# Expert feed-forward stage re-tiled: 256-row units, four to a chunk in two pairs, with an on-chip copy building the side-by-side rows

A Trainium2 kernel in raw Bass, reviewed for correctness before it was run.

## The reference

~~~python
import numpy as np
import jax
import jax.numpy as jnp
def _softmax(x, axis=-1):
    return jax.nn.softmax(x, axis=axis)
def _gelu(x):
    return jax.nn.gelu(x, approximate=True)
def _silu(x):
    return jax.nn.silu(x)
def _sigmoid(x):
    return jax.nn.sigmoid(x)
def _layernorm(x, axis=-1, eps=1e-05):
    m = jnp.mean(x, axis=axis, keepdims=True)
    v = jnp.var(x, axis=axis, keepdims=True)
    return (x - m) / jnp.sqrt(v + eps)
def _scatter_add(tgt, idx, src, axis=0):
    return tgt.at[idx].add(src)
def _segment_sum(src, seg, n):
    return jax.ops.segment_sum(src, seg, n)
kernel_name = 'mk_vit_tower_postln_d1_tok_img256_r4_6442ec'
def setup_inputs(seed: int=0):
    np.random.seed(seed)
    _w = jnp.asarray
    def _rec_inputs():
        import jax
        import jax.numpy as jnp
        _rk = jax.random.key(seed)
        x = -0.000395706 + 0.999959 * jax.random.normal(jax.random.fold_in(_rk, 1), (32, 1, 224, 224), jnp.float32)
        return x
    x = _rec_inputs()
    def _L0_tok_setup():
        import jax, jax.numpy as jnp
        import numpy as np
        IMAGE_SIZE = 224
        PATCH_SIZE = 7
        EMBED_DIM = 64
        NUM_PATCHES = (IMAGE_SIZE // PATCH_SIZE) ** 2
        PATCH_DIM = PATCH_SIZE ** 2
        key = jax.random.key(seed)
        kx, kw, kb, kp = jax.random.split(key, 4)
        x = jax.random.normal(kx, (64, 1, IMAGE_SIZE, IMAGE_SIZE), dtype=jnp.float32)
        bound = 1.0 / np.sqrt(PATCH_DIM)
        W = jax.random.uniform(kw, (EMBED_DIM, PATCH_DIM), minval=-bound, maxval=bound, dtype=jnp.float32)
        b = jax.random.uniform(kb, (EMBED_DIM,), minval=-bound, maxval=bound, dtype=jnp.float32)
        pos = jax.random.uniform(kp, (1, NUM_PATCHES, EMBED_DIM), dtype=jnp.float32)
        return {'x': x, 'W': W, 'b': b, 'pos': pos}
    _L0_tok_all = _L0_tok_setup()
    _L0_tok_in = {k: v for k, v in _L0_tok_all.items() if k in ('W', 'b', 'pos')}
    del _L0_tok_all
    def _L0_attn_setup():
        import jax, jax.numpy as jnp
        import numpy as np
        import math
        B, S, D = (4, 1024, 64)
        key = jax.random.key(seed)
        ks = jax.random.split(key, 9)
        s = 1.0 / math.sqrt(D)
        return {'src': jax.random.normal(ks[0], (B, S, D), dtype=jnp.float32), 'Wq': jax.random.normal(ks[1], (D, D), dtype=jnp.float32) * s, 'bq': jax.random.normal(ks[2], (D,), dtype=jnp.float32) * s, 'Wk': jax.random.normal(ks[3], (D, D), dtype=jnp.float32) * s, 'bk': jax.random.normal(ks[4], (D,), dtype=jnp.float32) * s, 'Wv': jax.random.normal(ks[5], (D, D), dtype=jnp.float32) * s, 'bv': jax.random.normal(ks[6], (D,), dtype=jnp.float32) * s, 'Wo': jax.random.normal(ks[7], (D, D), dtype=jnp.float32) * s, 'bo': jax.random.normal(ks[8], (D,), dtype=jnp.float32) * s}
    _L0_attn_all = _L0_attn_setup()
    _L0_attn_in = {k: v for k, v in _L0_attn_all.items() if k in ('Wq', 'bq', 'Wk', 'bk', 'Wv', 'bv', 'Wo', 'bo')}
    del _L0_attn_all
    def _L0_ffn_setup():
        import math
        import jax, jax.numpy as jnp
        import numpy as np
        CAPACITY_FACTOR = 1.25
        key = jax.random.key(seed)
        ks = jax.random.split(key, 5)
        B, L, D, F, E = (8, 2048, 64, 256, 8)
        h = jax.random.normal(ks[0], (B, L, D), dtype=jnp.float32)
        gate_w = jax.random.normal(ks[1], (D, E), dtype=jnp.float32) * 0.02
        gate_b = jnp.zeros((E,), dtype=jnp.float32)
        w1 = jax.random.normal(ks[2], (E, D, F), dtype=jnp.float32) * (1.0 / math.sqrt(D))
        b1 = jnp.zeros((E, F), dtype=jnp.float32)
        w2 = jax.random.normal(ks[3], (E, F, D), dtype=jnp.float32) * (1.0 / math.sqrt(F))
        b2 = jnp.zeros((E, D), dtype=jnp.float32)
        return {'h': h, 'gate_w': gate_w, 'gate_b': gate_b, 'w1': w1, 'b1': b1, 'w2': w2, 'b2': b2}
    _L0_ffn_all = _L0_ffn_setup()
    _L0_ffn_in = {k: v for k, v in _L0_ffn_all.items() if k in ('gate_w', 'gate_b', 'w1', 'b1', 'w2', 'b2')}
    del _L0_ffn_all
    return {'x': x, 'L0_tok_W': _L0_tok_in['W'], 'L0_tok_b': _L0_tok_in['b'], 'L0_tok_pos': _L0_tok_in['pos'], 'L0_attn_Wq': _L0_attn_in['Wq'], 'L0_attn_bq': _L0_attn_in['bq'], 'L0_attn_Wk': _L0_attn_in['Wk'], 'L0_attn_bk': _L0_attn_in['bk'], 'L0_attn_Wv': _L0_attn_in['Wv'], 'L0_attn_bv': _L0_attn_in['bv'], 'L0_attn_Wo': _L0_attn_in['Wo'], 'L0_attn_bo': _L0_attn_in['bo'], 'L0_ffn_gate_w': _L0_ffn_in['gate_w'], 'L0_ffn_gate_b': _L0_ffn_in['gate_b'], 'L0_ffn_w1': _L0_ffn_in['w1'], 'L0_ffn_b1': _L0_ffn_in['b1'], 'L0_ffn_w2': _L0_ffn_in['w2'], 'L0_ffn_b2': _L0_ffn_in['b2']}
def reference(x, L0_tok_W, L0_tok_b, L0_tok_pos, L0_attn_Wq, L0_attn_bq, L0_attn_Wk, L0_attn_bk, L0_attn_Wv, L0_attn_bv, L0_attn_Wo, L0_attn_bo, L0_ffn_gate_w, L0_ffn_gate_b, L0_ffn_w1, L0_ffn_b1, L0_ffn_w2, L0_ffn_b2):
    import jax
    import jax.numpy as jnp
    def _L0_tok_ref(x, W, b, pos):
        import jax, jax.numpy as jnp
        import numpy as np
        IMAGE_SIZE = 224
        PATCH_SIZE = 7
        EMBED_DIM = 64
        NUM_PATCHES = (IMAGE_SIZE // PATCH_SIZE) ** 2
        PATCH_DIM = PATCH_SIZE ** 2
        B = x.shape[0]
        p = PATCH_SIZE
        n = IMAGE_SIZE // p
        patches = x.reshape(B, n, p, n, p).transpose(0, 1, 3, 2, 4).reshape(B, n * n, p * p)
        out = jnp.einsum('bnd,ed->bne', patches, W) + b + pos
        return out
    def _L0_attn_ref(src, Wq, bq, Wk, bk, Wv, bv, Wo, bo):
        import jax, jax.numpy as jnp
        import numpy as np
        import math
        B, S, D = (4, 1024, 64)
        q = src @ Wq.T + bq
        k = src @ Wk.T + bk
        v = src @ Wv.T + bv
        row_mask = (q[:, :, 0] != 0) & (k[:, :, 0] != 0)
        mask = row_mask[:, :, None]
        scale = 1.0 / math.sqrt(D)
        scores = jnp.einsum('bid,bjd->bij', q, k) * scale
        scores = jnp.where(mask, scores, jnp.float32(-1000000000.0))
        prob = jax.nn.softmax(scores, axis=-1)
        prob = jnp.where(mask, prob, 0.0)
        out = jnp.einsum('bij,bjd->bid', prob, v)
        return out @ Wo.T + bo
    def _L0_ffn_ref(h, gate_w, gate_b, w1, b1, w2, b2):
        import math
        import jax, jax.numpy as jnp
        import numpy as np
        CAPACITY_FACTOR = 1.25
        B, L, D = h.shape
        E = gate_w.shape[1]
        T = B * L
        C = max(1, math.ceil(CAPACITY_FACTOR * T / E))
        x = h.reshape(T, D)
        logits = x @ gate_w + gate_b
        probs = jax.nn.softmax(logits, axis=-1)
        idx = jnp.argmax(probs, axis=-1)
        prb = jnp.take_along_axis(probs, idx[:, None], axis=1)[:, 0]
        one_hot = jax.nn.one_hot(idx, E, dtype=jnp.float32)
        pos = (jnp.cumsum(one_hot, axis=0) * one_hot).sum(-1).astype(jnp.int32) - 1
        kept = pos < C
        pos_safe = jnp.where(kept, pos, C)
        buf = jnp.zeros((E, C, D), dtype=h.dtype).at[idx, pos_safe].set(x, mode='drop')
        hmid = jax.nn.relu(jnp.einsum('ecd,edf->ecf', buf, w1) + b1[:, None, :])
        ybuf = jnp.einsum('ecf,efd->ecd', hmid, w2) + b2[:, None, :]
        pos_g = jnp.minimum(pos, C - 1)
        y_tok = ybuf[idx, pos_g] * (prb * kept)[:, None]
        y = y_tok.reshape(B, L, D)
        y = jnp.nan_to_num(y, nan=0.0, posinf=10000.0, neginf=-10000.0)
        return y
    h = _L0_tok_ref(x, L0_tok_W, L0_tok_b, L0_tok_pos)
    h = _layernorm(h + _L0_attn_ref(h, L0_attn_Wq, L0_attn_bq, L0_attn_Wk, L0_attn_bk, L0_attn_Wv, L0_attn_bv, L0_attn_Wo, L0_attn_bo), axis=-1)
    h = _layernorm(h + _L0_ffn_ref(h, L0_ffn_gate_w, L0_ffn_gate_b, L0_ffn_w1, L0_ffn_b1, L0_ffn_w2, L0_ffn_b2), axis=-1)
    return h
_drawn_inputs = setup_inputs
def setup_inputs(seed=0):
    import zlib
    import numpy as np
    out = dict(_drawn_inputs(seed))
    spreads = {'L0_ffn_gate_b': (0.0, 0.1), 'L0_ffn_b1': (0.0, 0.8), 'L0_ffn_b2': (0.0, 0.8)}
    factors = {'L0_attn_bq': 4.446, 'L0_attn_bk': 8.0}
    for name, (base, spread) in spreads.items():
        noise = np.random.default_rng([zlib.crc32(name.encode()), seed]).standard_normal(out[name].shape)
        drawn = base * np.exp(spread * noise) if base else spread * noise
        out[name] = jnp.asarray(drawn.astype(out[name].dtype))
    for name, factor in factors.items():
        out[name] = (out[name] * factor).astype(out[name].dtype)
    return out
~~~

## The kernel before

This version passed the check below.

Parts that the change does not touch are left out, as marked.

~~~python
from contextlib import ExitStack
import numpy as np
import concourse.bass as bass
from concourse import mybir
F32 = mybir.dt.float32
F32R = mybir.dt.float32r
BF16 = mybir.dt.bfloat16
U32 = mybir.dt.uint32
ALU = mybir.AluOpType
ACT = mybir.ActivationFunctionType
AX = mybir.AxisListType
NB = 32
S = 1024
D = 64
PATCH = 49
P = 128
NT = S // P
T = NB * S
E = 8
FF = 256
CAP = -(-5 * T // (4 * E))
EPS = 1e-5
FAR = float(1 << 20)
FMAX = 3.4028235e38
ROW = D + 2
KTOK = D + 1 + PATCH
KA = D + 1
CG = D + E
GH = CG + 2
GP = D - 1 + GH
GT = CG + 1
HALF = 512
HB = FF // P
W1C = FF + 1
W2C = HB * D + HB
UNIT = 512
UT = UNIT // P
CHR = 2 * UNIT
REGION = T + UNIT
DUMMY = E * REGION
SLOTS = DUMMY + UNIT
BIG = float(1 << 19)
PACK = 1 << 19
NC = (NB * S // UNIT + E) // 2
HOST = [*range(8, NB + 1)]
INSIDE = len(HOST)
def image_of(c):
    if c < INSIDE:
        return (HOST[c] - 3) // 2 * 2
    for n in (NB - 4, NB - 2):
        if c < n - 3:
            return n
    return NB - 1
IMAGE = [image_of(c) for c in range(NC)]
TABLES = sorted(set(IMAGE))
TAKEN = [2 * IMAGE.count(n) for n in TABLES]
STARTS = [sum(TAKEN[:i]) for i in range(len(TABLES))]
UNITS = sum(TAKEN)
LEFT = max(TAKEN)
LAST = IMAGE.index(NB - 1)
NBUF = 3
NOUT = 4
WIDE = (P, P, 1, E, E, NT, E, E * E, LEFT, E, E + 1)
DEEP = (KTOK, D, D, D, E, 1, KA)
def build(nc, x, posT, wqk, wide, deep, w1, w2, out):
    slots = nc.dram_tensor("slots", (SLOTS, ROW), F32, kind="Internal").ap()
    with ExitStack() as ctx:
        def sb(name, shape, dt=F32):
            return ctx.enter_context(nc.sbuf_tensor(name, shape, dt))
        def ps(name, shape):
            return ctx.enter_context(nc.psum_tensor(name, shape, F32))
        def sem(name):
            return ctx.enter_context(nc.semaphore(name))
        def views(tile, widths):
            at, parts = 0, []
            for w in widths:
                parts.append(tile[:, at:at + w])
                at += w
            return parts
        c_wide = sb("c_wide", [P, sum(WIDE)])
        c_deep = sb("c_deep", [D, sum(DEEP)])
        (c_id, c_strict, c_sum, c_desc, c_slot0, c_tok, c_gb, c_tri, c_unit, c_base,
         c_next) = views(c_wide, WIDE)
        w_t, c_centre, w_v, w_oT, w_g, w_bv, w_bl = views(c_deep, DEEP)
# ... lines 85 to 143 left out
        idx = sb("idx", [P, 2, NT], U32)
        rows = sb("rows", [P, 2, NT, ROW])
        t_cnt = sb("t_cnt", [P, E], U32)
        t_f = sb("t_f", [P, E], U32)
# ... lines 148 to 155 left out
        t_rb = sb("t_rb", [P, LEFT])
        t_m = sb("t_m", [P, E])
        t_l = sb("t_l", [P, E])
        t_x = sb("t_x", [P, E])
        t_up = sb("t_up", [P, E], U32)
        t_s = sb("t_s", [P, E + 1])
        t_ex = sb("t_ex", [P, LEFT])
        t_rc = sb("t_rc", [P, LEFT])
        tab = sb("tab", [P, UNITS], U32)
        b_w1 = sb("b_w1", [P, NBUF, W1C])
        b_w2 = sb("b_w2", [P, NBUF, 2, W2C])
        b_in = sb("b_in", [P, NBUF, 2, UT, ROW])
        b_x = sb("b_x", [P, NBUF, UT, 2 * D])
        b_xT = sb("b_xT", [P, UNIT])
        b_h = sb("b_h", [P, HB, 2, UNIT])
        b_yT = sb("b_yT", [P, UNIT])
        b_eps = sb("b_eps", [P, 1])
        b_p = sb("b_p", [P, NT, D])
        b_fin = sb("b_fin", [P, NT, D], mybir.dt.uint8)
        b_pos = sb("b_pos", [P, NT, D])
        b_neg = sb("b_neg", [P, NT, D])
        b_n = sb("b_n", [P, NT, D])
        b_u = sb("b_u", [P, NT, D])
        b_mu = sb("b_mu", [P, NT])
        b_mm = sb("b_mm", [P, NT])
# ... lines 181 to 184 left out
        b_rs = sb("b_rs", [P, NT])
        b_o = sb("b_o", [P, NOUT, NT, D])
        b_ix = sb("b_ix", [P, NOUT, NT], U32)
        p_misc = ps("p_misc", [P, 2, HALF])
        p_sm = ps("p_sm", [P, 2, HALF])
        p_st = ps("p_st", [P, 2, HALF])
        p_u = ps("p_u", [P, 2, HALF])
        def flat(t):
            return t[:, :, :].rearrange("p a b -> p (a b)")
        def tiles(t, w):
            return t[:, :, 0:4 * w].rearrange("p a (t c) -> p a t c", c=w)
        def four(ap):
            return ap.rearrange("p (a t) c -> p a t c", a=2)
        def per_token(ap, n):
            return ap.unsqueeze(2).broadcast_to([P, NT, n])
        def per_column_e(ap, n):
            return ap.unsqueeze(1).broadcast_to([P, n, E])
        def per_column(ap, n):
            return ap.unsqueeze(1).broadcast_to([P, NT, n])
        def unit_rows(at):
            return slots[bass.ds(at, UNIT), :].rearrange("(p j) w -> p j w", j=UT)
        out_rows = out.rearrange("b s d -> (b s) d")
        turned = tiles(p_misc, GT)
        p_pos = p_sm[:, 1, 0:NT * E].rearrange("p (j e) -> p j e", e=E)
        p_cnt = p_sm[:, 1, NT * E:NT * E + E]
        def banks(c):
            if c < INSIDE:
                return p_misc[:, 0, :], (p_misc, p_misc), p_misc[:, 0, :]
            return p_st[:, 0, :], (p_misc, p_u), p_sm[:, 0, :]
        def back_place(c):
            return p_misc[:, 1, :] if c < INSIDE and HOST[c] < NB else p_st[:, 1, :]
        def turned_back(c):
            return back_place(c).rearrange("p (j u d) -> p u j d", j=UT, d=D)
        w_loaded = sem("w_loaded")
        x_loaded = [sem(f"x_loaded{i}") for i in range(2)]
        spread_qk = [sem(f"spread_qk{i}") for i in range(3)]
        spread_r = [sem(f"spread_r{i}") for i in range(2)]
        free_stored = sem("free_stored")
        table_step = sem("table_step")
        table_ready = sem("table_ready")
        scattered = [sem(f"scattered{i}") for i in range(2)]
        const_set = sem("const_set")
# ... lines 227 to 251 left out
        vs_ready = sem("vs_ready")
        rstd_ready = sem("rstd_ready")
        gap_ready = sem("gap_ready")
        ex_ready = sem("ex_ready")
        oh_ready = sem("oh_ready")
        pos_done = sem("pos_done")
        pos_read = sem("pos_read")
        prob_ready = sem("prob_ready")
        c_loaded = [sem(f"c_loaded{i}") for i in range(NBUF)]
        b_t_done = sem("b_t_done")
        b_xT_ready = sem("b_xT_ready")
        b_h_done = sem("b_h_done")
        b_relu = sem("b_relu")
        b_y_done = sem("b_y_done")
        b_yT_ready = sem("b_yT_ready")
        b_back_done = sem("b_back_done")
        b_p_ready = sem("b_p_ready")
        b_clip_ready = sem("b_clip_ready")
        b_n_ready = sem("b_n_ready")
# ... lines 271 to 279 left out
        b_o_ready = sem("b_o_ready")
        b_scattered = [sem(f"b_scattered{i}") for i in range(NOUT)]
        set_link = sem("set_link")
        pool_step = sem("pool_step")
        POOL_SET = 2
        GS = 13
        NW = 5
        def of_parity(n, p, per):
            return (per // 2) * n + per - (per // 2) * p
        def run_windows(step, rounds):
# ... lines 290 to 292 left out
            rounds(zip(order[2:], order[1:], order))
        def chunk_of(b):
            return HOST.index(b) if b in HOST else None
        def max_place(n, j):
# ... lines 297 to 308 left out
        def _(sp):
            for dst, src in ((c_deep[:, :], deep), (w_qk[:, :], wqk), (c_wide[:, :], wide),
                             (xt[0:D, 0, :], posT), (xt[0:D, 1, :], posT)):
                sp.dma_start(dst, src).then_inc(w_loaded, 16)
            for p in range(2):
                sp.dma_start(xt[KA:KTOK, p, :], x[p, :, :]).then_inc(x_loaded[p], 16)
            sp.dma_start(xr[KA:KTOK, :], x[1, :, :]).then_inc(raw_loaded, 16)
            def store_free_rows():
                sp.wait_ge(pool_set, POOL_SET)
                for e in range(E + 1):
                    sp.dma_start(unit_rows(e * REGION), free[:, :, :]).then_inc(free_stored, 16)
            def load_patches(n, p):
                sp.wait_ge(v_done, 2 * n - 2)
                sp.wait_ge(w_loaded, 16 * NW)
                sp.dma_start(xt[KA:KTOK, p, :], x[n, :, :]).then_inc(x_loaded[p], 16)
            def load_chunk(c):
                r = c % NBUF
                sp.wait_ge(table_ready, TABLES.index(IMAGE[c]) + 1)
                at, e = [], []
                for u in range(2):
                    named = sp.value_load(tab[0:1, 2 * c + u:2 * c + u + 1], min_val=0,
                                          max_val=PACK * (E - 1) + DUMMY)
                    at.append((named & (PACK - 1)).with_bounds(min_val=0, max_val=DUMMY))
                    e.append((named >> 19).with_bounds(min_val=0, max_val=E - 1))
                if c == 0:
                    sp.wait_ge(free_stored, 16 * (E + 1))
                for p in range(2):
                    sp.wait_ge(scattered[p], 16 * NT * ((IMAGE[c] + 2 - p) // 2))
                if c >= NBUF:
                    sp.wait_ge(b_u_ready, c - NBUF + 1)
                    sp.wait_ge(b_yT_ready, c - NBUF + 1)
                for u in range(2):
                    sp.dma_start(b_x[:, r, :, u * D:(u + 1) * D], unit_rows(at[u])[:, :, 0:D])\
                        .then_inc(c_loaded[r], 16)
                    sp.dma_start(b_in[:, r, u, :, :], unit_rows(at[u])).then_inc(c_loaded[r], 16)
                    sp.dma_start(b_w1[u * D:(u + 1) * D, r, :], w1[bass.ds(e[u], 1), :, :].rearrange("a k f -> (a k) f"))\
                        .then_inc(c_loaded[r], 16)
                    sp.dma_start(b_w2[:, r, u, :], w2[bass.ds(e[u], 1), :, :].rearrange("a k f -> (a k) f"))\
                        .then_inc(c_loaded[r], 16)
            def step(b, c, third, has):
                par, tri = c % 2, (c + 2) % 3
                if b == 2:
                    store_free_rows()
                if has(2):
                    made, used = sp.lower_val(b + 3), sp.lower_val(NT * b)
                    sp.wait_ge(hi_ready, made)
                    sp.wait_ge(lo_ready, made)
                    if has(-1):
                        sp.wait_ge(st_done, used)
                    for dst, src in ((mQ[tri][0:D, :], hi[par][0:D, :]), (mQ[tri][D:P, :], hi[par][0:D, :]),
                                     (sK[tri][0:D, :], hi[par][D:P, :]), (sK[tri][D:P, :], lo[par][D:P, :])):
                        sp.dma_start(dst.bitcast(F32), src.bitcast(F32)).then_inc(spread_qk[tri], 16)
                if has(4):
                    sp.wait_ge(xl_ready, b + 4)
                    sp.wait_ge(w_loaded, 16 * NW)
                    sp.dma_start(xr[KA:KTOK, :], x[b + 4, :, :]).then_inc(raw_loaded, 16)
                if chunk_of(b + 1) is not None:
                    load_chunk(chunk_of(b + 1))
                if has(3) and has(0):
                    load_patches(b + 3, 1 - par)
                if has(2):
                    if has(0):
                        sp.wait_ge(st_done, NT * b + NT)
                    for dst, src in ((mR[par][0:D, :], lo[par][0:D, :]), (sR[par][0:D, :], hi[par][D:P, :])):
                        sp.dma_start(dst.bitcast(F32), src.bitcast(F32)).then_inc(spread_r[par], 16)
                if has(3) and has(1) and not has(0):
                    load_patches(b + 3, 1 - par)
            def rounds(alone):
                for c in range(INSIDE, NC):
                    load_chunk(c)
            run_windows(step, rounds)
            for r in range(NOUT):
                sp.wait_ge(b_scattered[r], 16 * NT * NC // NOUT)
        @block.tensor
        def _(pe):
            pe.wait_ge(w_loaded, 16 * NW)
            pe.wait_ge(setup_v, 1)
            pe.matmul(p_misc[0:D, 0, 0:D], w_v[:, :], w_oTp[:, :], start=True, stop=True)
            pe.matmul(p_misc[0:D, 1, 0:E], c_centre[:, :], w_g[:, :], start=True, stop=True)
            pe.matmul(p_sm[0:D, 0, 0:1], w_oTp[:, :], w_bv[:, :], start=True, stop=True)\
                .then_inc(setup_p, 1)
            pe.wait_ge(setup_v, 2)
            pe.matmul(p_st[0:KA, 0, 0:CG], w_bl[:, :], w_cg[:, :], start=True, stop=True)
            pe.matmul(p_st[:, 1, 0:CG], w_lj[:, :], w_cg[:, :], start=True, stop=True)\
                .then_inc(setup_p, 1)
            pe.matmul(p_u[0:KTOK, 0, 0:2 * D], w_e[:, :], w_qk[:, :], start=True, stop=True)
            pe.wait_ge(setup_v, 3)
            pe.matmul(p_u[0:KTOK, 1, 0:GP], w_e[:, :], w_all[:, :], start=True, stop=True)\
                .then_inc(setup_p, 1)
            pe.wait_ge(setup_v, 4)
            def qk_product(n, p):
# ... lines 400 to 402 left out
                after(pe, v_ready, 2 * n - 2)
                if chunk_of(n - 3) is not None:
                    pe.wait_ge(b_yT_ready, chunk_of(n - 3) + 1)
                for w, part in ((w_qkh, xh), (w_qkh, xl), (w_qkl, xh)):
                    for a in range(2):
                        last = pe.matmul(p_misc[:, a, :], w[:, :], part[0:KTOK, a * HALF:(a + 1) * HALF],
                                         start=(w is w_qkh and part is xh), stop=(w is w_qkl))
                last.then_inc(qk_done, 1)
            def project(n, p, r, qk_next):
                if r == 0:
                    pe.wait_ge(x_loaded[p], of_parity(n, p, 16))
                    if qk_next:
                        pe.wait_ge(lo_ready, n + 2)
                    after(pe, t_ready, n - 1)
                    if chunk_of(n - 1) is not None:
                        pe.wait_ge(b_xT_ready, chunk_of(n - 1) + 1)
                    if chunk_of(n - 2) is not None:
                        pe.wait_ge(b_p_ready, chunk_of(n - 2) + 1)
                else:
                    pe.wait_ge(v_ready, 2 * n + 1)
                    if chunk_of(n - 1) is not None:
                        pe.wait_ge(b_relu, 2 * HB * (chunk_of(n - 1) + 1))
                for j in range(4):
                    t = 4 * r + j
                    last = pe.matmul(p_misc[:, j // 2, (j % 2) * GP:(j % 2 + 1) * GP],
                                     xt[0:KTOK, p, t * P:(t + 1) * P], w_px[:, :], start=True, stop=True)
                last.then_inc(v_done, 1)
            def max_scores(n, t, nth, j):
                if j == 0:
                    pe.wait_ge(spread_qk[t], 64 * nth + 64)
                    after(pe, shift_ready, n)
                    after(pe, pos_read, n - 2)
                after(pe, max_done, j - 1 if isinstance(n, int) and n == 0 else NT * n + j)
                for a, keys in ((0, sK[t]), (1, hi[n % 2])):
                    h = slice(a * D, (a + 1) * D)
                    last = pe.matmul(max_place(n, j)[:, a, :], mQ[t][h, j * P:(j + 1) * P],
                                     keys[h, a * HALF:(a + 1) * HALF], start=True, stop=True)
                last.then_inc(sm_done, 1)
            def max_turn(n, p):
                wait_apart(pe, max_done, NT * n + NT)
                pe.transpose(p_sm[0:NT, 0, 0:P], mx[:, p, :], c_id[:, :]).then_inc(mt_done, 1)
            def scores(n, p, t, k):
                if k == 0:
# ... lines 446 to 451 left out
                for a in range(2):
                    last = pe.matmul(p_st[:, a, :], sR[p][0:D + NT, k * P:(k + 1) * P],
                                     mR[p][0:D + NT, a * HALF:(a + 1) * HALF], start=False, stop=True)
                last.then_inc(st_done, 1)
            def weighted_sum(n, p, r, halves=(0, 1)):
                if r == 0:
# ... lines 458 to 460 left out
                for a in halves:
                    for k in (2 * r, 2 * r + 1):
                        c = D * (k % 2)
                        last = pe.matmul(p_u[c:c + D, a, :], vv[:, p, k, :],
                                         pT[k % 4][:, a * HALF:(a + 1) * HALF],
                                         start=(r == 0), stop=(r == 3))
                if 1 in halves:
                    last.then_inc(pv_done, 1)
            def turn_sums(n, qk_next):
                pe.wait_ge(u_ready, n + 1)
                if qk_next:
                    pe.wait_ge(lo_ready, n + 4)
                else:
                    after(pe, v_ready, 2 * min(n + 2, NB))
                    if chunk_of(n) is not None:
                        pe.wait_ge(b_yT_ready, chunk_of(n) + 1)
                for j in range(NT):
                    last = pe.matmul(p_misc[:, j // 4, (j % 4) * GT:(j % 4 + 1) * GT],
                                     uu[:, j * P:(j + 1) * P], w_j[:, :], start=True, stop=True)
                last.then_inc(turn_done, 1)
            def rows_turn(c):
                r = c % NBUF
                pe.wait_ge(c_loaded[r], 128 * (c // NBUF) + 128)
                if c < INSIDE:
                    pe.wait_ge(t_ready, min(HOST[c], NB))
                elif c == INSIDE:
                    pe.wait_ge(exp_done, NT * NB)
                else:
                    pe.wait_ge(b_xT_ready, c)
                for j in range(UT):
                    last = pe.transpose(banks(c)[0][:, j * P:(j + 1) * P], b_x[:, r, j, :], c_id[:, :])
                last.then_inc(b_t_done, 1)
            def turn_back(c):
                place = back_place(c)
                pe.wait_ge(b_yT_ready, c + 1)
                if c >= 1:
                    pe.wait_ge(b_p_ready, c)
                for j in range(UT):
                    last = pe.transpose(place[:, j * P:(j + 1) * P], b_yT[:, j * P:(j + 1) * P], c_id[:, :])
                last.then_inc(b_back_done, 1)
            def up(c, f):
                r, place = c % NBUF, banks(c)[1][f]
                if f == 0:
                    pe.wait_ge(b_xT_ready, c + 1)
                    if c < INSIDE:
                        pe.wait_ge(v_ready, min(2 * (HOST[c] + 1) + 1, 2 * NB))
                        after(pe, b_p_ready, c)
                    elif c == INSIDE:
                        pe.wait_ge(t_ready, NB)
                if c < INSIDE and f == 1:
                    pe.wait_ge(b_relu, 2 * HB * c + 2)
                if c == INSIDE and f == 1:
                    pe.wait_ge(u_ready, NB)
                if c > INSIDE:
                    pe.wait_ge(b_relu, 2 * HB * (c - 1) + 2 * f + 2)
                for u in range(2):
                    h = slice(u * D, (u + 1) * D)
                    pe.matmul(place[:, u, :], b_w1[h, r, f * P:(f + 1) * P], b_xT[h, :], start=True, stop=True)\
                        .then_inc(b_h_done, 1)
            def down(c):
                r, place = c % NBUF, banks(c)[2]
                pe.wait_ge(b_relu, 2 * HB * (c + 1))
                if c < INSIDE:
                    pe.wait_ge(v_ready, min(2 * (HOST[c] + 1) + 2, 2 * NB))
                elif c == INSIDE:
                    pe.wait_ge(shift_ready, NB)
                if c >= 1:
                    pe.wait_ge(b_yT_ready, c)
                for f in range(HB):
                    for u in range(2):
                        last = pe.matmul(place[u * D:(u + 1) * D, :], b_w2[:, r, u, f * D:(f + 1) * D],
                                         b_h[:, f, u, :], start=(f == 0), stop=(f == HB - 1))
                last.then_inc(b_y_done, 1)
            def positions(n):
                pe.wait_ge(oh_ready, n + 1)
                after(pe, tail_g, GS * n)
                pe.wait_ge(max_done, NT * min(n + 3, NB) if isinstance(n, int) else NT * n + 3 * NT)
                if n in TABLES:
                    pe.matmul(p_cnt, ones16[:, :], acc[:, :], start=True, stop=False)
                    pe.matmul(p_cnt, ones16[:, :], ohs[:, :], start=False, stop=True)
                pe.matmul(p_pos, ones16[:, :], per_column(acc[:, :], E), start=True, stop=False)
                for j in range(NT):
                    pe.matmul(p_pos[:, j:NT, :], id16[:, :],
                              oh[:, j, :].unsqueeze(1).broadcast_to([P, NT - j, E]),
                              start=False, stop=False, skip_group_check=j > 0)
                pe.matmul(p_pos, strict16[:, :], per_column(ohs[:, :], E), start=False, stop=True)\
                    .then_inc(pos_done, 1)
            def step(b, c, third, has):
# ... lines 549 to 556 left out
                for k in range(NT):
# ... lines 558 to 569 left out
                    if back is not None and b <= NB and k == 2:
                        pe.wait_ge(t_ready, min(b, NB))
                        turn_back(back)
                    if m is not None and k in (4, 5):
# ... lines 574 to 587 left out
            def rounds(alone):
                for c, back, _ in alone:
                    if c is not None:
                        rows_turn(c)
                    if back is not None:
                        if back == INSIDE - 1:
                            pe.wait_ge(exp_done, NT * NB)
                        turn_back(back)
                    if c is not None:
# ... lines 597 to 601 left out
        def _(act):
            act.wait_ge(const_set, 1)
            act.wait_ge(w_loaded, 16 * NW)
            act.wait_ge(x_loaded[0], 16)
            act.activation(xh[0:KTOK, :], xt[0:KTOK, 0, :], ACT.Copy).then_inc(xh_ready, 1)
            act.wait_ge(setup_v, 4)
            def qk_high(n, p, t, nth):
                act.wait_ge(qk_done, n + 1)
                if not isinstance(n, int) or n >= 2:
                    act.wait_ge(spread_qk[t], 64 * nth + 64)
                    act.wait_ge(spread_r[p], of_parity(n - 2, p, 32))
                    act.wait_ge(sm_done, NT * n - NT)
                act.activation(hi[p][:, :], flat(p_misc), ACT.Copy).then_inc(hi_ready, 1)
            def split_high(n):
                act.wait_ge(raw_loaded, 16 * n)
                act.wait_ge(qk_done, n)
                act.activation(xh[D:KTOK, :], xr[D:KTOK, :], ACT.Copy).then_inc(xh_ready, 1)
            def v_copy(n, p, r):
                act.wait_ge(v_done, 2 * n + r + 1)
# ... lines 621 to 623 left out
                pv = p_misc[:, :, 0:2 * GP].rearrange("p a (t c) -> p a t c", c=GP)
                t = slice(4 * r, 4 * r + 4)
                act.activation(vv[:, p, t, 0:D - 1].rearrange("p (a t) c -> p a t c", a=2),
                               pv[:, :, :, 0:D - 1], ACT.Copy)
                act.activation(hh[:, p, t, :].rearrange("p (a t) c -> p a t c", a=2),
                               pv[:, :, :, D - 1:GP], ACT.Copy).then_inc(v_ready, 1)
            def exponent(n, k):
                act.wait_ge(st_done, NT * n + k + 1)
                after(act, pv_done, 4 * n + k // 2 - 1)
                act.activation(pT[k % 4][:, :], flat(p_st), ACT.Exp).then_inc(exp_done, 1)
            def u_copy(n):
                act.wait_ge(pv_done, 4 * n + 4)
                after(act, turn_done, n)
                act.activation(uu[:, :], flat(p_u), ACT.Copy).then_inc(u_ready, 1)
            def square(n):
                act.wait_ge(uc_ready, n + 1)
                after(act, vs_ready, n)
                act.activation(sq[:, :, :], uc[:, :, 0:D], ACT.Square).then_inc(sq_ready, 1)
            def gate_exp(n):
                act.wait_ge(gap_ready, n + 1)
                after(act, prob_ready, n)
                act.activation(ex[:, :, :], ld[:, :, :], ACT.Exp).then_inc(ex_ready, 1)
            def xT_copy(c):
                act.wait_ge(b_t_done, c + 1)
                if c >= 1:
                    act.wait_ge(b_h_done, 2 * HB * c)
                act.activation(b_xT[:, :], banks(c)[0], ACT.Copy).then_inc(b_xT_ready, 1)
            def rectify(c, f):
                r, place = c % NBUF, banks(c)[1][f]
                if c >= 1:
                    act.wait_ge(b_y_done, c)
                for u in range(2):
                    act.wait_ge(b_h_done, 2 * HB * c + 2 * f + u + 1)
                    act.activation(b_h[:, f, u, :], place[:, u, :], ACT.Relu,
                                   bias=b_w2[:, r, u, HB * D + f:HB * D + f + 1]).then_inc(b_relu, 1)
            def sums_copy(c):
                r = c % NBUF
                act.wait_ge(b_y_done, c + 1)
                if c >= 1:
                    act.wait_ge(b_back_done, c)
                act.activation(b_yT[:, :], banks(c)[2], ACT.Identity, bias=b_w1[:, r, FF:W1C])\
                    .then_inc(b_yT_ready, 1)
            def squares(c):
                act.wait_ge(b_c_ready, c + 1)
                if c >= 1:
                    act.wait_ge(b_vs_ready, c)
                act.activation(b_sq[:, :, :], b_c[:, :, :], ACT.Square).then_inc(b_sq_ready, 1)
            def deviation(c):
                act.wait_ge(b_vs_ready, c + 1)
                if c >= 1:
                    act.wait_ge(b_rs_ready, c)
                act.activation(b_sd[:, :], b_vs[:, :], ACT.Sqrt, bias=b_eps[:, 0:1], scale=1.0 / D)\
                    .then_inc(b_sd_ready, 1)
            def step(b, c, third, has):
                par = c % 2
                q = 1 - par
                m, back, done = chunk_of(b), chunk_of(b - 1), chunk_of(b - 2)
                if has(2):
                    qk_high(b + 2, par, c % 3, third(0))
                for k in range(NT):
                    if k == 1 and has(-1):
                        u_copy(b - 1)
                    if k == 1 and has(3):
                        split_high(b + 3)
                    if done is not None and b <= NB and k == 2:
                        deviation(done)
                    if has(0):
                        exponent(b, k)
                    if m is not None and k == 2:
# ... lines 693 to 701 left out
                if m is not None:
                    sums_copy(m)
                if back is not None and b <= NB:
                    squares(back)
            def rounds(alone):
                for c, back, done in alone:
                    if done is not None:
                        deviation(done)
                    if c is not None:
                        xT_copy(c)
                        rectify(c, 0)
                        rectify(c, 1)
                        sums_copy(c)
                    if back is not None:
                        squares(back)
            run_windows(step, rounds)
        @block.vector
        def _(dve):
            links = [1]
# ... lines 721 to 786 left out
            def shift(n, p):
                dve.wait_ge(mt_done, n + 1)
                after(dve, st_done, NT * n - NT)
                dve.tensor_tensor(
                    mR[p][D:D + NT, :].rearrange("p (b c) -> p b c", c=P),
                    p_sm[0:NT, 0, 0:P].unsqueeze(1).broadcast_to([NT, NT, P]),
                    c_neg[:, :].unsqueeze(2).broadcast_to([NT, NT, P]), ALU.mult).then_inc(shift_ready, 1)
            TS = 3
            def attend(n, p):
# ... lines 796 to 806 left out
                dve.tensor_tensor(four(tt[:, :, :]), turned[:, :, :, 0:CG],
                                  four(per_token(rm[:, :], CG)), ALU.mult).then_inc(t_ready, 1)
            def sum_squares(n):
                dve.wait_ge(sq_ready, n + 1)
# ... lines 811 to 866 left out
            def unit_places(n):
# ... lines 868 to 876 left out
                dve.scalar_tensor_tensor(out=tab[:, at:at + k], in0=t_ex[:, 0:k], scalar=float(PACK),
                                         in1=t_rc[:, 0:k], op0=ALU.mult, op1=ALU.add).then_inc(table_ready, 1)
            def take_units(n):
                rows_taken = float(UNIT * TAKEN[TABLES.index(n)])
# ... lines 881 to 885 left out
            def slot_index(n, p):
                dve.wait_ge(pos_done, n + 1)
                if n in TABLES:
                    count_rows()
                gate_step(n, 8, dve.scalar_tensor_tensor(out=kp[:, :, :], in0=p_pos, scalar=float(CAP),
                                                         in1=oh[:, :, :], op0=ALU.is_le, op1=ALU.mult))
                dve.tensor_tensor(pa[:, :, :], p_pos, per_column(c_slot0[:, :], E), ALU.add)\
                    .then_inc(pos_read, 1)
                dve.wait_ge(pos_read, n + 1)
                gate_step(n, 9, dve.tensor_tensor(pc[:, :, :], pa[:, :, :], oh[:, :, :], ALU.mult))
                gate_step(n, 10, dve.tensor_reduce(si[:, :], pc[:, :, :], AX.X, ALU.add))
                gate_step(n, 11, dve.tensor_reduce(kept[:, :], kp[:, :, :], AX.X, ALU.add))
                after(dve, scattered[p], of_parity(n - 2, p, 16 * NT) if n >= 2 else 0)
                dve.tensor_tensor(rows[:, p, :, D], kept[:, :], pr[:, :], ALU.mult).then_inc(prob_ready, 1)
                gate_step(n, 12, dve.tensor_copy(idx[:, p, :], si[:, :]))
                with nc.allow_low_precision("counts up to 256"):
                    gate_step(n, 13, dve.tensor_tensor(acc[:, :], acc[:, :], ohs[:, :], ALU.add))
            def weigh(c):
                r = c % NBUF
                dve.wait_ge(b_back_done, c + 1)
                if c >= 1:
                    dve.wait_ge(b_num_ready, c)
                dve.tensor_tensor(b_p[:, :, :].rearrange("p (u j) d -> p u j d", u=2), turned_back(c),
                                  b_in[:, r, :, :, D].unsqueeze(3).broadcast_to([P, 2, UT, D]), ALU.mult)\
                    .then_inc(b_p_ready, 1)
            def finite(c):
                dve.wait_ge(b_p_ready, c + 1)
                dve.tensor_scalar(b_fin[:, :, :], b_p[:, :, :], 0.0, 0.0, ALU.mult, ALU.is_equal)
                dve.tensor_scalar(b_pos[:, :, :], b_p[:, :, :], 0.0, 1e4, ALU.max, ALU.min)
            def to_numbers(c):
                if c >= 1:
                    dve.wait_ge(b_u_ready, c)
                dve.tensor_scalar(b_neg[:, :, :], b_p[:, :, :], 0.0, -1e4, ALU.min, ALU.max)\
# ... lines 919 to 923 left out
            def residual_sum(c):
                r, o = c % NBUF, c % NOUT
                dve.wait_ge(b_num_ready, c + 1)
                if c >= NOUT:
                    dve.wait_ge(b_scattered[o], 16 * NT * (c // NOUT))
                dve.tensor_copy(b_ix[:, o, :].rearrange("p (u j) -> p u j", u=2), b_in[:, r, :, :, D + 1])
                dve.tensor_tensor(b_u[:, :, :].rearrange("p (u j) d -> p u j d", u=2),
                                  b_n[:, :, :].rearrange("p (u j) d -> p u j d", u=2), b_in[:, r, :, :, 0:D], ALU.add)\
                    .then_inc(b_u_ready, 1)
                dve.wait_ge(b_u_ready, c + 1)
                dve.tensor_reduce(b_mu[:, :], b_u[:, :, :], AX.X, ALU.add).then_inc(b_mu_ready, 1)
            def centre(c):
                dve.wait_ge(b_mu_ready, c + 1)
                dve.tensor_scalar(b_mm[:, :], b_mu[:, :], 1.0 / D, None, ALU.mult).then_inc(b_mm_ready, 1)
                dve.wait_ge(b_mm_ready, c + 1)
                if c >= 1:
# ... lines 940 to 1027 left out
        def _(pool):
            pool.memset(free[:, :, :], 0.0).then_inc(pool_set, 1)
            pool.wait_ge(pool_set, 1)
            pool.memset(free[:, :, D + 1:ROW], FAR).then_inc(pool_set, 1)
            pool.wait_ge(w_loaded, 16 * NW)
            pool.wait_ge(const_set, 2)
# ... lines 1034 to 1037 left out
            PS = 2
# ... lines 1039 to 1068 left out
            def spread_out(c, tiles=range(NT)):
                o = c % NOUT
                pool.wait_ge(b_o_ready, c + 1)
                if c == LAST and 0 in tiles:
                    for i in range(NOUT):
                        pool.wait_ge(b_scattered[i], 16 * NT * len(range(i, LAST, NOUT)))
                for j in tiles:
                    pool.indirect_dma_start(out_rows, bass.IndirectOffsetOnAxis(ap=b_ix[:, o, j:j + 1], axis=0),
                                            b_o[:, o, j, :], None, bounds_check=T - 1,
                                            oob_is_err=False).then_inc(b_scattered[o], 16)
            def step(b, c, third, has):
                par = c % 2
# ... lines 1081 to 1109 left out
_INS = ["x", "posT", "wqk", "wide", "deep", "w1", "w2"]
def kernel(x, L0_tok_W, L0_tok_b, L0_tok_pos, L0_attn_Wq, L0_attn_bq, L0_attn_Wk, L0_attn_bk, L0_attn_Wv,
# ... lines 1112 to 1153 left out
    for name in _INS:
        a = np.ascontiguousarray(arrays[name])
        given[f"in_{name}"] = a
        args.append(nc.dram_tensor(f"in_{name}", a.shape, mybir.dt.from_np(a.dtype), kind="ExternalInput").ap())
    out = nc.dram_tensor("out_0", (NB, S, D), F32, kind="ExternalOutput").ap()
# ... lines 1159 to 1162 left out
~~~

## The change

The routed expert stage now cuts each expert's rows into 256-row units instead of 512, so less work goes into partly filled units and the chunk count drops from 36 to 34. A chunk still carries 1024 rows, now as two pairs of units, each unit with its own expert weights. Smaller units also let the first chunk start two images earlier, at step 6. The second DMA of every unit's rows is dropped: ScalarE copies them from `b_in` into a single `b_x` buffer that the transposes read.

~~~diff
--- before.py
+++ after.py
@@ -32,29 +32,30 @@
 HALF = 512
 HB = FF // P
 W1C = FF + 1
 W2C = HB * D + HB
-UNIT = 512
+UNIT = 256
 UT = UNIT // P
-CHR = 2 * UNIT
+PAIRS = 2
+CT = PAIRS * UT
 REGION = T + UNIT
 DUMMY = E * REGION
 SLOTS = DUMMY + UNIT
 BIG = float(1 << 19)
 PACK = 1 << 19
-NC = (NB * S // UNIT + E) // 2
-HOST = [*range(8, NB + 1)]
+NC = (NB * S // UNIT + E) // 4
+HOST = [*range(6, NB + 1)]
 INSIDE = len(HOST)
 def image_of(c):
     if c < INSIDE:
         return (HOST[c] - 3) // 2 * 2
     for n in (NB - 4, NB - 2):
-        if c < n - 3:
+        if c < n - 1:
             return n
     return NB - 1
 IMAGE = [image_of(c) for c in range(NC)]
 TABLES = sorted(set(IMAGE))
-TAKEN = [2 * IMAGE.count(n) for n in TABLES]
+TAKEN = [4 * IMAGE.count(n) for n in TABLES]
 STARTS = [sum(TAKEN[:i]) for i in range(len(TABLES))]
 UNITS = sum(TAKEN)
 LEFT = max(TAKEN)
 LAST = IMAGE.index(NB - 1)
@@ -161,15 +162,15 @@
         t_s = sb("t_s", [P, E + 1])
         t_ex = sb("t_ex", [P, LEFT])
         t_rc = sb("t_rc", [P, LEFT])
         tab = sb("tab", [P, UNITS], U32)
-        b_w1 = sb("b_w1", [P, NBUF, W1C])
-        b_w2 = sb("b_w2", [P, NBUF, 2, W2C])
-        b_in = sb("b_in", [P, NBUF, 2, UT, ROW])
-        b_x = sb("b_x", [P, NBUF, UT, 2 * D])
-        b_xT = sb("b_xT", [P, UNIT])
-        b_h = sb("b_h", [P, HB, 2, UNIT])
-        b_yT = sb("b_yT", [P, UNIT])
+        b_w1 = sb("b_w1", [P, NBUF, PAIRS, W1C])
+        b_w2 = sb("b_w2", [P, NBUF, PAIRS, 2, W2C])
+        b_in = sb("b_in", [P, NBUF, 2, CT, ROW])
+        b_x = sb("b_x", [P, CT, 2 * D])
+        b_xT = sb("b_xT", [P, PAIRS, UNIT])
+        b_h = sb("b_h", [P, HB, 2, PAIRS, UNIT])
+        b_yT = sb("b_yT", [P, PAIRS, UNIT])
         b_eps = sb("b_eps", [P, 1])
         b_p = sb("b_p", [P, NT, D])
         b_fin = sb("b_fin", [P, NT, D], mybir.dt.uint8)
         b_pos = sb("b_pos", [P, NT, D])
@@ -213,9 +214,9 @@
             return p_st[:, 0, :], (p_misc, p_u), p_sm[:, 0, :]
         def back_place(c):
             return p_misc[:, 1, :] if c < INSIDE and HOST[c] < NB else p_st[:, 1, :]
         def turned_back(c):
-            return back_place(c).rearrange("p (j u d) -> p u j d", j=UT, d=D)
+            return back_place(c).rearrange("p (j u d) -> p u j d", j=CT, d=D)
         w_loaded = sem("w_loaded")
         x_loaded = [sem(f"x_loaded{i}") for i in range(2)]
         spread_qk = [sem(f"spread_qk{i}") for i in range(3)]
         spread_r = [sem(f"spread_r{i}") for i in range(2)]
@@ -257,8 +258,9 @@
         pos_done = sem("pos_done")
         pos_read = sem("pos_read")
         prob_ready = sem("prob_ready")
         c_loaded = [sem(f"c_loaded{i}") for i in range(NBUF)]
+        b_x_ready = sem("b_x_ready")
         b_t_done = sem("b_t_done")
         b_xT_ready = sem("b_xT_ready")
         b_h_done = sem("b_h_done")
         b_relu = sem("b_relu")
@@ -324,10 +326,10 @@
             def load_chunk(c):
                 r = c % NBUF
                 sp.wait_ge(table_ready, TABLES.index(IMAGE[c]) + 1)
                 at, e = [], []
-                for u in range(2):
-                    named = sp.value_load(tab[0:1, 2 * c + u:2 * c + u + 1], min_val=0,
+                for u in range(2 * PAIRS):
+                    named = sp.value_load(tab[0:1, 2 * PAIRS * c + u:2 * PAIRS * c + u + 1], min_val=0,
                                           max_val=PACK * (E - 1) + DUMMY)
                     at.append((named & (PACK - 1)).with_bounds(min_val=0, max_val=DUMMY))
                     e.append((named >> 19).with_bounds(min_val=0, max_val=E - 1))
                 if c == 0:
@@ -336,15 +338,15 @@
                     sp.wait_ge(scattered[p], 16 * NT * ((IMAGE[c] + 2 - p) // 2))
                 if c >= NBUF:
                     sp.wait_ge(b_u_ready, c - NBUF + 1)
                     sp.wait_ge(b_yT_ready, c - NBUF + 1)
-                for u in range(2):
-                    sp.dma_start(b_x[:, r, :, u * D:(u + 1) * D], unit_rows(at[u])[:, :, 0:D])\
-                        .then_inc(c_loaded[r], 16)
-                    sp.dma_start(b_in[:, r, u, :, :], unit_rows(at[u])).then_inc(c_loaded[r], 16)
-                    sp.dma_start(b_w1[u * D:(u + 1) * D, r, :], w1[bass.ds(e[u], 1), :, :].rearrange("a k f -> (a k) f"))\
-                        .then_inc(c_loaded[r], 16)
-                    sp.dma_start(b_w2[:, r, u, :], w2[bass.ds(e[u], 1), :, :].rearrange("a k f -> (a k) f"))\
+                for k in range(2 * PAIRS):
+                    v, u = k // 2, k % 2
+                    t = slice(v * UT, (v + 1) * UT)
+                    sp.dma_start(b_in[:, r, u, t, :], unit_rows(at[k])).then_inc(c_loaded[r], 16)
+                    sp.dma_start(b_w1[u * D:(u + 1) * D, r, v, :],
+                                 w1[bass.ds(e[k], 1), :, :].rearrange("a k f -> (a k) f")).then_inc(c_loaded[r], 16)
+                    sp.dma_start(b_w2[:, r, v, u, :], w2[bass.ds(e[k], 1), :, :].rearrange("a k f -> (a k) f"))\
                         .then_inc(c_loaded[r], 16)
             def step(b, c, third, has):
                 par, tri = c % 2, (c + 2) % 3
                 if b == 2:
@@ -377,9 +379,9 @@
                 for c in range(INSIDE, NC):
                     load_chunk(c)
             run_windows(step, rounds)
             for r in range(NOUT):
-                sp.wait_ge(b_scattered[r], 16 * NT * NC // NOUT)
+                sp.wait_ge(b_scattered[r], 16 * NT * len(range(r, NC, NOUT)))
         @block.tensor
         def _(pe):
             pe.wait_ge(w_loaded, 16 * NW)
             pe.wait_ge(setup_v, 1)
@@ -420,9 +422,9 @@
                         pe.wait_ge(b_p_ready, chunk_of(n - 2) + 1)
                 else:
                     pe.wait_ge(v_ready, 2 * n + 1)
                     if chunk_of(n - 1) is not None:
-                        pe.wait_ge(b_relu, 2 * HB * (chunk_of(n - 1) + 1))
+                        pe.wait_ge(b_relu, 2 * PAIRS * HB * (chunk_of(n - 1) + 1))
                 for j in range(4):
                     t = 4 * r + j
                     last = pe.matmul(p_misc[:, j // 2, (j % 2) * GP:(j % 2 + 1) * GP],
                                      xt[0:KTOK, p, t * P:(t + 1) * P], w_px[:, :], start=True, stop=True)
@@ -479,25 +481,26 @@
                                      uu[:, j * P:(j + 1) * P], w_j[:, :], start=True, stop=True)
                 last.then_inc(turn_done, 1)
             def rows_turn(c):
                 r = c % NBUF
-                pe.wait_ge(c_loaded[r], 128 * (c // NBUF) + 128)
+                pe.wait_ge(c_loaded[r], 96 * PAIRS * (c // NBUF + 1))
+                pe.wait_ge(b_x_ready, c + 1)
                 if c < INSIDE:
                     pe.wait_ge(t_ready, min(HOST[c], NB))
                 elif c == INSIDE:
                     pe.wait_ge(exp_done, NT * NB)
                 else:
                     pe.wait_ge(b_xT_ready, c)
-                for j in range(UT):
-                    last = pe.transpose(banks(c)[0][:, j * P:(j + 1) * P], b_x[:, r, j, :], c_id[:, :])
+                for j in range(CT):
+                    last = pe.transpose(banks(c)[0][:, j * P:(j + 1) * P], b_x[:, j, :], c_id[:, :])
                 last.then_inc(b_t_done, 1)
             def turn_back(c):
                 place = back_place(c)
                 pe.wait_ge(b_yT_ready, c + 1)
                 if c >= 1:
                     pe.wait_ge(b_p_ready, c)
-                for j in range(UT):
-                    last = pe.transpose(place[:, j * P:(j + 1) * P], b_yT[:, j * P:(j + 1) * P], c_id[:, :])
+                for j in range(CT):
+                    last = pe.transpose(place[:, j * P:(j + 1) * P], b_yT[:, j // UT, j % UT * P:(j % UT + 1) * P], c_id[:, :])
                 last.then_inc(b_back_done, 1)
             def up(c, f):
                 r, place = c % NBUF, banks(c)[1][f]
                 if f == 0:
@@ -507,30 +510,33 @@
                         after(pe, b_p_ready, c)
                     elif c == INSIDE:
                         pe.wait_ge(t_ready, NB)
                 if c < INSIDE and f == 1:
-                    pe.wait_ge(b_relu, 2 * HB * c + 2)
+                    pe.wait_ge(b_relu, 2 * PAIRS * HB * c + 2 * PAIRS)
                 if c == INSIDE and f == 1:
                     pe.wait_ge(u_ready, NB)
                 if c > INSIDE:
-                    pe.wait_ge(b_relu, 2 * HB * (c - 1) + 2 * f + 2)
-                for u in range(2):
-                    h = slice(u * D, (u + 1) * D)
-                    pe.matmul(place[:, u, :], b_w1[h, r, f * P:(f + 1) * P], b_xT[h, :], start=True, stop=True)\
-                        .then_inc(b_h_done, 1)
+                    pe.wait_ge(b_relu, 2 * PAIRS * HB * (c - 1) + 2 * PAIRS * (f + 1))
+                for v in range(PAIRS):
+                    for u in range(2):
+                        h = slice(u * D, (u + 1) * D)
+                        pe.matmul(place[:, u, v * UNIT:(v + 1) * UNIT], b_w1[h, r, v, f * P:(f + 1) * P],
+                                  b_xT[h, v, :], start=True, stop=True).then_inc(b_h_done, 1)
             def down(c):
                 r, place = c % NBUF, banks(c)[2]
-                pe.wait_ge(b_relu, 2 * HB * (c + 1))
+                pe.wait_ge(b_relu, 2 * PAIRS * HB * (c + 1))
                 if c < INSIDE:
                     pe.wait_ge(v_ready, min(2 * (HOST[c] + 1) + 2, 2 * NB))
                 elif c == INSIDE:
                     pe.wait_ge(shift_ready, NB)
                 if c >= 1:
                     pe.wait_ge(b_yT_ready, c)
-                for f in range(HB):
-                    for u in range(2):
-                        last = pe.matmul(place[u * D:(u + 1) * D, :], b_w2[:, r, u, f * D:(f + 1) * D],
-                                         b_h[:, f, u, :], start=(f == 0), stop=(f == HB - 1))
+                for v in range(PAIRS):
+                    for f in range(HB):
+                        for u in range(2):
+                            last = pe.matmul(place[u * D:(u + 1) * D, v * UNIT:(v + 1) * UNIT],
+                                             b_w2[:, r, v, u, f * D:(f + 1) * D], b_h[:, f, u, v, :],
+                                             start=(f == 0), stop=(f == HB - 1))
                 last.then_inc(b_y_done, 1)
             def positions(n):
                 pe.wait_ge(oh_ready, n + 1)
                 after(pe, tail_g, GS * n)
@@ -642,28 +648,38 @@
             def gate_exp(n):
                 act.wait_ge(gap_ready, n + 1)
                 after(act, prob_ready, n)
                 act.activation(ex[:, :, :], ld[:, :, :], ACT.Exp).then_inc(ex_ready, 1)
+            def rows_beside(c):
+                r = c % NBUF
+                act.wait_ge(c_loaded[r], 96 * PAIRS * (c // NBUF + 1))
+                if c >= 1:
+                    act.wait_ge(b_t_done, c)
+                act.activation(b_x[:, :, :].rearrange("p j (u d) -> p u j d", d=D), b_in[:, r, :, :, 0:D], ACT.Copy)\
+                    .then_inc(b_x_ready, 1)
             def xT_copy(c):
                 act.wait_ge(b_t_done, c + 1)
                 if c >= 1:
-                    act.wait_ge(b_h_done, 2 * HB * c)
-                act.activation(b_xT[:, :], banks(c)[0], ACT.Copy).then_inc(b_xT_ready, 1)
+                    act.wait_ge(b_h_done, 2 * PAIRS * HB * c)
+                act.activation(b_xT[:, :, :].rearrange("p v r -> p (v r)"), banks(c)[0], ACT.Copy)\
+                    .then_inc(b_xT_ready, 1)
             def rectify(c, f):
                 r, place = c % NBUF, banks(c)[1][f]
                 if c >= 1:
                     act.wait_ge(b_y_done, c)
                 for u in range(2):
-                    act.wait_ge(b_h_done, 2 * HB * c + 2 * f + u + 1)
-                    act.activation(b_h[:, f, u, :], place[:, u, :], ACT.Relu,
-                                   bias=b_w2[:, r, u, HB * D + f:HB * D + f + 1]).then_inc(b_relu, 1)
+                    act.wait_ge(b_h_done, 2 * PAIRS * (HB * c + f) + 2 * (PAIRS - 1) + u + 1)
+                    for v in range(PAIRS):
+                        act.activation(b_h[:, f, u, v, :], place[:, u, v * UNIT:(v + 1) * UNIT], ACT.Relu,
+                                       bias=b_w2[:, r, v, u, HB * D + f:HB * D + f + 1]).then_inc(b_relu, 1)
             def sums_copy(c):
                 r = c % NBUF
                 act.wait_ge(b_y_done, c + 1)
                 if c >= 1:
                     act.wait_ge(b_back_done, c)
-                act.activation(b_yT[:, :], banks(c)[2], ACT.Identity, bias=b_w1[:, r, FF:W1C])\
-                    .then_inc(b_yT_ready, 1)
+                act.activation(b_yT[:, 0, :], banks(c)[2][:, 0:UNIT], ACT.Identity, bias=b_w1[:, r, 0, FF:W1C])
+                act.activation(b_yT[:, 1, :], banks(c)[2][:, UNIT:2 * UNIT], ACT.Identity,
+                               bias=b_w1[:, r, 1, FF:W1C]).then_inc(b_yT_ready, 1)
             def squares(c):
                 act.wait_ge(b_c_ready, c + 1)
                 if c >= 1:
                     act.wait_ge(b_vs_ready, c)
@@ -679,8 +695,10 @@
                 q = 1 - par
                 m, back, done = chunk_of(b), chunk_of(b - 1), chunk_of(b - 2)
                 if has(2):
                     qk_high(b + 2, par, c % 3, third(0))
+                if m is not None:
+                    rows_beside(m)
                 for k in range(NT):
                     if k == 1 and has(-1):
                         u_copy(b - 1)
                     if k == 1 and has(3):
@@ -707,8 +725,9 @@
                 for c, back, done in alone:
                     if done is not None:
                         deviation(done)
                     if c is not None:
+                        rows_beside(c)
                         xT_copy(c)
                         rectify(c, 0)
                         rectify(c, 1)
                         sums_copy(c)
@@ -905,9 +924,9 @@
                 dve.wait_ge(b_back_done, c + 1)
                 if c >= 1:
                     dve.wait_ge(b_num_ready, c)
                 dve.tensor_tensor(b_p[:, :, :].rearrange("p (u j) d -> p u j d", u=2), turned_back(c),
-                                  b_in[:, r, :, :, D].unsqueeze(3).broadcast_to([P, 2, UT, D]), ALU.mult)\
+                                  b_in[:, r, :, :, D].unsqueeze(3).broadcast_to([P, 2, CT, D]), ALU.mult)\
                     .then_inc(b_p_ready, 1)
             def finite(c):
                 dve.wait_ge(b_p_ready, c + 1)
                 dve.tensor_scalar(b_fin[:, :, :], b_p[:, :, :], 0.0, 0.0, ALU.mult, ALU.is_equal)
~~~

## The check

The check is the build for the chip, then a run in the instruction-level simulator with its race detector on. The run must end, and the outputs must be finite and agree with the reference within bounds. The ways it can end:

A. it passes
B. a data race: two accesses to the same memory (SBUF, PSUM or DRAM) that nothing orders, a PSUM bank conflict among them
C. a semaphore race: a wait that different increments can meet, or an increment or clear that is not ordered with a wait and can change what the wait sees
D. deadlock or hang: instructions wait on each other for ever, whether the build finds the cycle, the simulator stops, or the run times out
E. NaN or inf turns up in an output or on the way
F. wrong values: finite, but they differ from the reference by more than the check allows
G. a read of memory that was never written or still holds another tile's data, or an access out of bounds
H. the build refuses the kernel: no space, an operand or instruction that the hardware rules do not allow, or a check of the builder such as low-precision accumulation
I. the chip stops the program with an error

## The review, before the run

**Unit supply.** `HOST` has 27 entries, `NC` = 136 // 4 = 34, and 7 chunks run alone. After image n, eight experts hold at least 4(n+1) − 7 = 4n − 3 full units.
- Chunks mapped to images up to n need 4(n − 1): 4 of 5 at n=2, 12 of 13 at n=4, 108 of 109 at n=28.
- At n=30, 29 chunks need 116 of 117.
- The last table has 20 entries. The 3072 rows left need at most 19 units, partial ones included.

`SLOTS` = 264448 stays below `PACK`, and packed values stay below 2^24.

**`c_loaded`.** Four units with three DMAs each give 12·16 = 192 per chunk, which matches `96 * PAIRS * (c // NBUF + 1)` on both PE and ScalarE. The next increment on that semaphore follows `b_u_ready` and `b_yT_ready` of chunk c, both downstream of those waits.

**`b_x`, now single.** ScalarE writes it after `act.wait_ge(b_t_done, c)`, so the previous transposes have read it. PE reads it after `b_x_ready` reaches c+1. ScalarE's read of `b_in` precedes its own `sums_copy(c)`, and SP waits for that through `b_yT_ready` before refilling the slot.

**`b_h_done` and `b_relu`.** Each f posts four increments in the order v0u0, v0u1, v1u0, v1u1. The rectify wait is 8c + 4f + 3 for u=0 and + 4 for u=1, so both v halves of that u are finished. While ScalarE reads bank u=0, the one matmul of that f that may be running writes bank u=1. The waits 8c+4, 8(c−1)+4(f+1) and 8(c+1), and the one in `project`, agree with eight increments per chunk.

**PSUM groups.** In `down`, v is the outer loop, so the v=0 sums are closed before v=1's `start` clears the bank's written bits. The Trainium skill's PSUM page says `start` clears bits and not data, so the finished columns survive. The two u halves are in different quadrants. In `up`, every matmul is a complete group.

**Layouts.** Transpose j = 2v + jj lands at columns j·128, which is `b_xT[:, v, jj*128:]` after flattening. `turn_back` inverts this with `j // UT` and `j % UT * P`. `turned_back`, `weigh` and `residual_sum` all use [P, 2, 4, ...], and `CT` = 4 equals the old `UT`. The `b2` bias is applied per v half and `b1` per (v, u).

**Output semaphores.** 34 chunks over four slots give 9, 9, 8, 8, and the final wait uses `len(range(r, NC, NOUT))`. `LAST` = 29, and its wait covers chunks 0 to 28.

**Deadlock.** This place deserves the least trust. `rows_beside(m)` makes ScalarE wait for the load at the start of step b, before `exponent(b, 0)` and `u_copy(b - 1)`. Previously only PE waited for it, and later in the step.
- SP issues that load in step b−1, after `hi_ready` ≥ b+2 and `xl_ready` ≥ b+3. ScalarE's step b−1 feeds both.
- The load also needs the table and scatter of image b−3 or b−4. `max_scores(b)` waits for `pos_read` ≥ b−2, so `slot_index(b-3)` must get through its position read before the scores of image b.
- The table and scatter calls themselves are out of view. The host mapping implies step n+2 = b−1 or b−2, in which case no cycle closes.
- In the alone rounds, the load needs only chunk c−3 finished.

**Space.** `b_w1` and `b_w2` grow by about 6.2 KB per partition, `b_x` shrinks by 4 KB, and `tab` grows by 256 B. The net is roughly +2 KB, and one semaphore is added. The full SBUF total is not visible.

**Other residual risks.** The hidden table arithmetic must use `UNIT` rather than a literal, as the visible `UNIT * TAKEN` does. Units of the last table that overlap each other would scatter the same output rows without order. The old version had the same exposure and passed. Numerics are otherwise unchanged, since the added copy is fp32 to fp32.

Chances: A 78%, B 5%, C 2%, D 5%, E 1%, F 4%, G 1%, H 3%, I 1%.
Forecast: A.

## The result

The version passed the check. It also gave the right result on a Trainium2 chip.

## Which parts matter

Each of these was run through the same check:

- the change without its part at lines 340 to 483 (from `for u in range(2):`) of the kernel before: was refused by the build ("IndexError: too many indices for AP: access pattern is 3-dimensional, but 4 were indexed /   line 381, in _: run_windows(step, rounds) /   line 293, in run_windows: step(b, b % 6, lambda k: (b + k) // 3, lambda k: 0 <= b + k < NB)")
- the change without its part at lines 490 to 522 (from `for j in range(UT):`) of the kernel before: was refused by the build ("IndexError: too many indices for AP: access pattern is 3-dimensional, but 4 were indexed /   line 605, in _: run_windows(step, rounds) /   line 293, in run_windows: step(b, b % 6, lambda k: (b + k) // 3, lambda k: 0 <= b + k < NB)")

## Why

The version passed. The two runs with a part left out settle little beyond shapes. Both were refused at build with "too many indices for AP". In each restored part the only operand with four indices on a tensor that now has three dimensions is `b_x`: the old load's `b_x[:, r, :, u * D:(u + 1) * D]` and the old transpose's `b_x[:, r, j, :]`. They show that the new `b_x` shape needs the new loads and the new transposes. They say nothing of whether any one wait is needed. The slips described below were not run.

**Loads.** A chunk issues four units of three DMAs, 4·3·16 = 192 increments on `c_loaded[r]`. PE and ScalarE both wait for `96 * PAIRS * (c // NBUF + 1)`, which is 192 per use of the slot. The old 128 per use would have been met with at least a third of that load's increments missing. No later load can fill the count early, because the slot's next load, for chunk c + 3, first waits for `b_u_ready` and `b_yT_ready` of chunk c.

**The single `b_x`.** ScalarE rewrites it after `act.wait_ge(b_t_done, c)`, when chunk c − 1's transposes are done. PE reads it after `pe.wait_ge(b_x_ready, c + 1)`. ScalarE's new read of `b_in` leads through `b_x_ready`, the transposes and the later stages to `b_yT_ready`, for which SP waits before refilling the slot.

**Hidden layer.** Each f posts four increments in the order v0u0, v0u1, v1u0, v1u1. `rectify` waits for 8c + 4f + 3 at u=0 and 8c + 4f + 4 at u=1, so both v halves of that bank are written. Without the term `2 * (PAIRS - 1)`, ScalarE could read bank u=0 while v1u0 is still being written there.

**Accumulation in `down`.** Both v halves lie in one bank and the same quadrants. The Trainium skill's PSUM page says that a start clears the written bits of the whole bank in those quadrants, but not the data. With `for v in range(PAIRS):` outermost, the v=0 sums are complete before v=1 starts. With f outermost, v=1's start would clear v=0's bits, and the f=1 product would overwrite the f=0 sum.

**Final wait.** 34 chunks over four slots are 9, 9, 8 and 8. The old `16 * NT * NC // NOUT` gives 1088, while slots 2 and 3 receive only 1024. SP would have waited for ever, so `len(range(r, NC, NOUT))` is essential.

**Unit supply.** Chunks mapped to images up to n take 4(n − 1) units for the even n from 2 to 28, and 116 at n = 30. At least 4n − 3 full units exist after image n. The last table has 20 places for at most 19 units.

**The early wait on ScalarE.** SP issues the load in step b − 1; ScalarE waits for it in step b. While `has(2)` holds, `qk_high(b + 2)` comes first in ScalarE's step b and waits for `sm_done` ≥ NT·(b + 1). That covers `max_scores(b)`, which is gated on `pos_read` at b − 2, so `slot_index(b - 3)` has already read its positions. The table and scatter calls are left out above, as is the `after` helper. For the remaining part, and for the steps without `qk_high`, the completed run is the evidence.

## On a chip

A simulator pass leaves open the real finishing order of the twelve DMAs that share `c_loaded[r]`; the Trainium skill's DMA page says that only the full count shows the data has landed, and the code waits for all 192. The version also gave the right result on a Trainium2 chip; nothing shown says how many runs that covers.

## The review in hindsight

The forecast of A was right. The counts decided it: 192 increments per load, 8c + 4f + 3 and + 4 in `rectify`, slots of 9, 9, 8 and 8, and the unit supply with at least one full unit spare until the last table.

The deadlock paragraph stopped short of visible code. It cited `max_scores(b)` and `pos_read`, but did not add that `qk_high(b + 2)` stands before `rows_beside(m)` on ScalarE and itself waits through `act.wait_ge(sm_done, NT * n - NT)`. That line closes part of the doubt for the steps where `has(2)` holds.

One sentence was too narrow: "In the alone rounds, the load needs only chunk c−3 finished." `load_chunk` also waits there for `table_ready` and `scattered`. The conclusion stands.

The review also did not discuss that `sums_copy` became two activations with an increment on the second only. The unchanged `v_copy` has the same form.

## What to carry to other kernels

When a tile size and the number of units per chunk change, recompute every semaphore threshold from the new increments per trip, including final waits that divide a total evenly. When two column ranges now share a PSUM bank and quadrants, check that the loop order closes one accumulation group before the next start, since a start clears the written bits of the whole bank there. A part whose removal is refused for a shape error shows only that the shapes belong together, not that its waits are needed.
